# A change to a kernel

A Trainium2 kernel in raw Bass. Each change is traced through the code before it is run; then its result is given, and at the end why.

## The inputs

From the reference program:

~~~python
kernel_name = 'mk_decoder_preln_d1_seqx_r4_af1ab0'
~~~

The reference program's inputs, by name, type and shape:

~~~text
x: float32 [2, 512, 1024]
ctx_4096: float32 [2, 1024, 1024]
L0_attn_w_qkv: float32 [1536, 1024]
L0_attn_b_qkv: float32 [1536]
L0_attn_w_o: float32 [1024, 1024]
L0_attn_b_o: float32 [1024]
L0_xattn_x1_scale: float32 [1]
L0_xattn_x1_zp: float32 [1]
L0_xattn_x2_scale: float32 [1]
L0_xattn_x2_zp: float32 [1]
L0_ffn_W_org: float32 [1024, 1024]
L0_ffn_lora_down: float32 [8, 1024, 64]
L0_ffn_lora_up: float32 [8, 64, 1024]
L0_ffn_lora_keys: float32 [8, 128]
L0_ffn_Wq: float32 [128, 1024]
~~~

## The kernel

This version passes the check below. Parts that the changes do not touch are left out, as marked.

~~~python
from contextlib import ExitStack
import concourse.bass as bass
from concourse import mybir
F32 = mybir.dt.float32
F32R = mybir.dt.float32r
BF16 = mybir.dt.bfloat16
I32 = mybir.dt.int32
ALU = mybir.AluOpType
ACT = mybir.ActivationFunctionType
AX_X = mybir.AxisListType.X
P = 128
B, S, D = 2, 512, 1024
HD = 32
NH, NKV = 32, 8
GROUP = NH // NKV
NT = S // P
KD = D // P
CHUNKS = NKV // 2
QW = 2 * GROUP * HD
KW = 2 * HD
CW = QW + 2 * KW
NW = 512
NN = D // NW
# ... lines 24 to 26 left out
KCTX = 1024 // P
# ... lines 28 to 32 left out
ROUND = 12582912.0
HALF_RANGE = 128.0
W_SLOTS = 8
STAGE_SLOTS = 4
# ... lines 37 to 40 left out
DMA_LATENCY = 2000
# ... lines 42 to 45 left out
class Program:
# ... lines 47 to 54 left out
    def issue(self, engine, call, after=(), signal=None, by=1, n=NW):
        at = self.clock[engine]
        for token in after:
            if token is None:
                continue
            at = max(at, self.time[token])
            name, value = token
            if self.waited[engine].get(name, 0) < value:
                self.waited[engine][name] = value
                self.queue[engine].append(("wait", name, value))
        self.queue[engine].append(("do", call, signal, by))
        fixed, per_column = COST[engine]
        self.clock[engine] = done = at + fixed + per_column * n
        if engine == "sync":
            self.clock[engine] = at + fixed
            self.dma_clock = max(self.dma_clock, at) + per_column * n
            done = self.dma_clock + DMA_LATENCY
        if signal is None:
            return None
        assert self.owner.setdefault(signal, engine) == engine
        self.value[signal] = self.value.get(signal, 0) + by
        token = signal, self.value[signal]
        self.time[token] = done + SIGNAL[engine]
        return token
# ... lines 79 to 87 left out
def decoder_layer(nc, x, ctx_kv, w_qkv, b_qkv, w_o, b_o, w_org, lora_down, lora_up, keys, w_q,
                  quant, rope, ident, ident_b, mask_b, out):
    prog = Program()
    with ExitStack() as stack:
        def sb(name, shape, dt=F32):
            return stack.enter_context(nc.sbuf_tensor(name, shape, dt))
        def bank(name):
            return stack.enter_context(nc.psum_tensor(name, [P, 512], F32))
        act_t = [sb(f"act_t{i}", [P, 2, KD, S], F32R) for i in range(3)]
        NORM_T, ATTN_T, FFN_T, LORA_T = (0, 2), (1, 0), (1, 0), (2, 1)
        def quantised_t(b, k):
            return act_t[1][:, 0, k, :] if b == 0 else act_t[2][:, k // 4, 4 + k % 4, :]
        xres = sb("xres", [P, NT, D])
        xnorm = sb("xnorm", [P, 2, D])
        w_hi = sb("w_hi", [P, W_SLOTS, NW], F32R)
        w_lo = sb("w_lo", [P, W_SLOTS, NW], F32R)
        stage = sb("stage", [P, STAGE_SLOTS, NW])
# ... lines 105 to 112 stand in the diff
        prob = prob_all[:, 0:P_SLOTS, :]
        prob_t = prob_all[:, P_SLOTS:P_SLOTS + PROBT_SLOTS, :]
        residual = [xres, prob_all[:, 0:NT * D // S, :].rearrange("p (t a) c -> p t (a c)", t=NT)]
        neg_max = sb("neg_max", [P, 2, NT * GROUP])
        row_sum = sb("row_sum", [P, 2, NT * GROUP])
        inv_sum = sb("inv_sum", [P, NT * GROUP])
# ... lines 119 to 133 stand in the diff
        mean_var = sb("mean_var", [P, NT, 2])
        ln_s = sb("ln_s", [P, 4, NT])
        ln_i = sb("ln_i", [P, 2, NT], I32)
        tok_sum = sb("tok_sum", [P, NT, KD])
        mean_t = sb("mean_t", [P, KD])
        mean_r = sb("mean_r", [P, KD, 2], F32R)
        route = sb("route", [P, 2])
        query_w = rope_tmp[:, 0, :]
        soft = sb("soft", [P, 4])
        coef = sb("coef", [P, 2, E])
# ... lines 144 to 148 left out
        misc_bank = bank("misc")
        ready = {}
        issue = prog.issue
        for name in ["misc", "xnorm0", "xnorm1", "bias", "dense0", "dense1", "pv", "inv_wide",
# ... lines 153 to 157 left out
        take = ready.pop
        streams = {}
        single = []
        PRIORITY = {"single": 0, "values": 1, "turn": 2, "heads": 3, "score": 3, "norm": 4, "normed": 4,
                    "invert": 0, "fetch": 5, "start": 6, "bias": 5, "prepare": 5, "dense": 6}
        def add(stream, engines, needs, fn):
            streams.setdefault(stream, []).append((engines, needs, fn))
        def then(engines, needs, fn):
            single.append((engines, needs, fn))
        def order_steps():
            while True:
                best = None
                heads = [(name, steps[0]) for name, steps in streams.items() if steps]
                heads += [("single", step) for step in single]
                for name, step in heads:
                    engines, needs, _ = step
                    if any(k not in ready for k in needs):
                        continue
                    at = max([prog.time.get(ready[k], 0.0) for k in needs] + [0.0])
                    for engine in engines:
                        free = prog.clock[engine]
                        start = max(free, at)
                        if name in ATTENTION and at <= free + SLACK:
                            start = free
                        if engine != "tensor" and len(engines) > 1:
                            start += WORK.get((engine, len(engines)), 0)
                        key = (start, PRIORITY[name])
                        if best is None or key < best[0]:
                            best = (key, name, step, engine)
# ... lines 187 to 197 left out
        def copy(engine, dst, src, after, name, n):
            if engine == "scalar":
                return issue(engine, lambda e: e.activation(dst, src, ACT.Copy), after=after,
                             signal=f"a_{name}", n=n)
            return issue(engine, lambda e: e.tensor_copy(dst, src), after=after,
                         signal=f"{engine[0]}_{name}", n=n)
        def offset(engine, dst, src, after, name, n):
            if engine == "scalar":
                return issue(engine, lambda e: e.activation(dst, src, ACT.Copy, bias=-(ROUND + HALF_RANGE)),
                             after=after, signal=f"a_{name}", n=n)
            return issue(engine, lambda e: e.tensor_scalar(dst, src, -(ROUND + HALF_RANGE), None, ALU.add),
                         after=after, signal=f"v_{name}", n=n / 2)
        def subtract(engine, dst, a, b, after, name, n):
            return issue(engine, lambda e: e.tensor_tensor(dst, a, b, ALU.subtract), after=after,
                         signal=f"{engine[0]}_{name}", n=n)
        def load(dst, src, name):
            ready[name] = issue("sync", lambda e: e.dma_start(dst, src), signal=f"dma_{name}", by=16)
        def load_constants():
            load(rope_sb[:, :, :, :], rope.rearrange("(t p) a j -> p t a j", p=P), "rope")
            load(identb_sb[:, :], ident_b, "identb")
            load(mask_sb[:, :], mask_b, "mask")
            load(keys_sb[:, :], keys, "keys")
            load(quant_sb[:, :], quant.to_broadcast([P, 4]), "quant")
# ... lines 221 to 232 stand in the diff
            p = len(pieces)
            pieces.append((kind, source, width))
            s, slot = p % STAGE_SLOTS, f"w{p % W_SLOTS}"
            raw = stage[:, s, 0:width]
            dst = raw if len(source.shape) == 2 else raw.rearrange("p (a c) -> p a c", a=source.shape[1])
            hi, lo = slot_hi(p, 0, width), slot_lo(p, 0, width)
            def fetch(_):
                ready[("landed", p)] = issue("sync", lambda e: e.dma_start(dst, source), n=width,
                                             after=[take(f"stage{s}")], signal=f"dma_stage{s}", by=16)
            def round_off(engine):
                ready[("hi", p)] = copy(engine, hi, raw, [ready[("landed", p)], take(slot)], "whi", width)
                then(["vector", "gpsimd"], [("hi", p)], rest)
            def rest(engine):
                ready[("piece", p)] = ready[f"stage{s}"] = subtract(
                    engine, lo, raw, hi.bitcast(F32), [ready[("hi", p)], ready[("landed", p)]], "wlo", width)
            def scale_low(_):
                ready[("scaled", p)] = scale_clip_low(raw, 2, width, [ready[("landed", p)], ready["quant_sb"]], "qctx")
                then(["vector"], [("scaled", p)], high_round)
            def high_round(_):
                ready[("rounded", p)] = clip_high_round(raw, width, [ready[("scaled", p)]], "qctx")
                then(["vector", "scalar"], [("rounded", p), slot], centre)
            def centre(engine):
                after = [ready[("rounded", p)], take(slot)]
                ready[("piece", p)] = ready[f"stage{s}"] = offset(engine, hi, raw, after, "qctx", width)
            add("fetch", ["sync"], [f"stage{s}"], fetch)
            if kind == "split":
                add("prepare", ["scalar"], [("landed", p), slot], round_off)
            else:
                add("prepare", ["scalar"], [("landed", p), "quant_sb"], scale_low)
# ... lines 262 to 266 left out
        def scale_clip_low(raw, which, n, after, name):
            return issue("scalar", lambda e: e.activation(
                raw, raw, ACT.Relu, bias=quant_sb[:, which + 1:which + 2], scale=inv_scale[:, which:which + 1]),
                after=after, signal=f"a_{name}", n=n)
        def clip_high_round(raw, n, after, name):
            return issue("vector", lambda e: e.tensor_scalar(raw, raw, 255.0, ROUND, ALU.min, ALU.add),
                         after=after, signal=f"v_{name}", n=n / 2)
        def ln_step(call, after=(), n=1):
            return issue("vector", call, after=after, signal="v_ln", n=n)
        def norm_stats(src, t, key, after):
            ln_step(lambda e: e.bn_stats(stats[:, t % 2, 0, :], src[:, 0:512]),
                    after + [ready.get(("stats_free", t % 2))], 512)
            token = ln_step(lambda e: e.bn_stats(stats[:, t % 2, 1, :], src[:, 512:1024]), (), 512)
            ready[("stats_free", t % 2)] = ready[(key, 0)] = ln_step(
# ... lines 281 to 284 left out
            chain = [lambda e: e.tensor_scalar(ve, var, EPS, None, ALU.add),
                     lambda e: e.tensor_scalar(bits, ve.bitcast(I32), 1, None, ALU.logical_shift_right),
                     lambda e: e.tensor_scalar(guess, bits, -1.0, RSQRT_SEED, ALU.mult, ALU.add),
                     lambda e: e.tensor_scalar(vh, ve, -0.5, None, ALU.mult)]
            for i in range(3):
                g = guess.bitcast(F32) if i == 0 else y
                chain.append(lambda e, g=g: e.scalar_tensor_tensor(tmp, g, vh, g, ALU.mult, ALU.mult))
                chain.append(lambda e, g=g: e.scalar_tensor_tensor(y, tmp, 1.5, g, ALU.add, ALU.mult))
            def link(i):
                def run(_):
                    ready[(key, i + 1)] = ln_step(chain[i], [ready[(key, i)]])
                    if i + 1 < len(chain):
                        link(i + 1)
                    else:
                        ready[key] = ready[(key, i + 1)]
                then(["vector"], [(key, i)], run)
            link(0)
        def norm_apply(src, dst, t, after):
            return ln_step(lambda e: e.tensor_scalar(dst, src, mean_var[:, t, 0:1], ln_s[:, 2, t:t + 1],
                                                     ALU.subtract, ALU.mult), after, D)
        def layer_norm(b, t, needs, key, then_what):
            slot = f"xnorm{t % 2}"
            def measure(_):
                norm_stats(residual[b][:, t, :], t, (key, "root"), [ready[k] for k in needs])
                then(["vector"], [slot, (key, "root")], apply)
            def apply(_):
                ready[key] = norm_apply(residual[b][:, t, :], xnorm[:, t % 2, :], t,
# ... lines 312 to 318 stand in the diff
                after = [ready[k] for k in needs] + [take(bank), ready["ident"]]
# ... lines 320 to 340 stand in the diff
        tiles_begun = [0]
        def gemm(name, count, kts, width, pids, moving_is_weight, act, needs, finish, finish_needs=lambda n: [],
                 engine="vector", passes=3, sum_first=False,
                 keep_first=False):
            tiles = ([-1] if sum_first else []) + list(range(count))
            for n in tiles:
                turn = tiles_begun[0] % 2
                tiles_begun[0] += 1
                bank, dst = f"dense{turn}", dense_bank[turn]
                for k in range(kts):
                    p = pids[k]
                    if n < 0:
                        pairs = [(ones_r[:, :], slot_hi(p, 0, width))]
# ... lines 354 to 362 left out
                    def multiply(_, n=n, k=k, p=p, pairs=pairs, bank=bank, dst=dst):
                        after = [ready[("piece", p)]] + [ready[x] for x in needs(n, k)]
                        if k == 0:
                            after.append(take(bank))
# ... lines 367 to 374 left out
                        if k == kts - 1:
                            ready[(name, n, "sum")] = token
                            then([engine], [(name, n, "sum")] + finish_needs(n),
                                 lambda _: finish(n, dst, token, bank))
                    add("dense", ["tensor"], [("piece", p)] + list(needs(n, k)) + ([bank] if k == 0 else []),
                        multiply)
        def halves_of(region):
            return lambda t, half: [region[:, part, 4 * half:4 * half + 4, t * P:(t + 1) * P] for part in range(2)]
        def norm_inputs(b):
            for t in range(NT):
                key = ("normed1", b, t)
# ... lines 386 to 391 left out
                for half in range(2):
                    bank, psum = (f"probt{half}", probt_bank[half]) if b == 0 else ("misc", misc_bank)
                    add("normed", ["tensor"], [key, bank], transpose_half(
                        xres[:, t, :], halves_of(act_t[NORM_T[b]]), t, half, [key], 2, bank, psum,
                        ("norm1", b, t, half), ("xres_free", b, t) if half else None))
        def load_x(b, t, free, key, res=xres):
# ... lines 398 to 417 left out
        def project(n):
# ... lines 419 to 428 left out
            def finish(t, src, token, bank):
                dst = qkv[:, buf, t, :]
                done = issue("vector", lambda e: e.tensor_tensor(dst, src[:, 0:CW], bias[:, :], ALU.add),
# ... lines 432 to 436 left out
                def turn_both(_):
                    ready[("qkv", n, t)] = rotate(buf, t, QW, 2, rotate(buf, t, 0, 2 * GROUP, done))
                then(["gpsimd"], [("biased", n, t), "rope"], turn_both)
            src_t = act_t[NORM_T[b]]
            gemm(("project", n), NT, KD, CW, pids, True,
                 lambda t, k, part: src_t[:, part, k, t * P:(t + 1) * P],
                 lambda t, k: [("norm1", b, t, k // 4)] + (slot_read if k == KD - 1 else []), finish,
                 lambda t: [("bias", n)] + slot_read)
        def out_project(b):
            res = residual[b]
            free = [("xres_free", 1, t) for t in range(NT)] if b == 0 else [("pv", groups - 1, NT - 1)]
            for t in range(NT):
                then(["sync"], free, lambda _, t=t: load_x(
                    b, t, [ready[k] for k in free], ("x_again", b, t), res))
            def load_bo(_):
                ready[("bo", b)] = issue("sync", lambda e: e.dma_start(xnorm[:, 0, :], b_o.to_broadcast([P, D])),
                                         after=[take("xnorm0")], signal="dma_bo", by=16, n=D)
                for t in range(NT):
                    then(["gpsimd"], [("bo", b), ("x_again", b, t)], lambda _, t=t: add_bo(t))
            def add_bo(t):
                ready[("x_bias", b, t)] = issue("gpsimd", lambda e: e.tensor_tensor(
                    res[:, t, :], res[:, t, :], xnorm[:, 0, :], ALU.add),
                    after=[ready[("bo", b)], ready[("x_again", b, t)]], signal="g_xbias", n=D)
                if all(("x_bias", b, t) in ready for t in range(NT)):
                    ready["xnorm0"] = ready[("x_bias", b, t)]
            then(["sync"], ["xnorm0"] + free, load_bo)
            src_t = act_t[ATTN_T[b]]
            for nb in range(NN):
                pids = [add_piece("split", w_o[k * P:(k + 1) * P, nb * NW:(nb + 1) * NW], NW)
                        for k in range(KD)]
                def finish(t, src, token, bank, nb=nb):
                    dst = residual[b][:, t, nb * NW:(nb + 1) * NW]
                    ready[("attended", b, t, nb)] = ready[bank] = issue(
                        "vector", lambda e: e.tensor_tensor(dst, src[:, :], dst, ALU.add),
                        after=[token, ready[("x_bias", b, t)]], signal="v_res")
                    if nb == NN - 1:
                        layer_norm(b, t, [("attended", b, t, nb)], ("plain2", b, t), lambda: quantise_tile(b, t))
                gemm(("out", b, nb), NT, KD, NW, pids, True,
                     lambda t, k, part: src_t[:, part, k, t * P:(t + 1) * P],
                     lambda t, k: [("attn", b, k)], finish, lambda t: [("x_bias", b, t)])
        def quantise_tile(b, t):
            tile = xnorm[:, t % 2, :]
            def first(_):
# ... lines 480 to 487 stand in the diff
            dst = halves_of(act_t[FFN_T[b]])
            if which == 2 and b == 1:
                def dst(t, half):
                    return act_t[2][:, half, 4:8, t * P:(t + 1) * P], None
# ... lines 492 to 536 stand in the diff
                        for k in range(KCTX)]
                first, ctx_sum = pids[0], slot_lo(pids[0], 0, NW)
                def finish(t, src, token, bank, nb=nb, first=first, ctx_sum=ctx_sum):
                    if t < 0:
                        ready[("ctx_sum", b, nb)] = ready[bank] = issue("vector", lambda e: e.tensor_scalar(
                            ctx_sum, src[:, :], shift[:, 1:2], None, ALU.mult),
                            after=[token, ready["quant_sb"]], signal="v_cross")
                        return
                    done = issue("vector", lambda e: e.scalar_tensor_tensor(
                        src[:, :], src[:, :], row_corr[:, t:t + 1], ctx_sum, ALU.add, ALU.add),
                        after=[token, ready[("row_corr", b, t)], ready[("ctx_sum", b, nb)]], signal="v_cross")
                    if t == NT - 1:
                        ready[f"w{first % W_SLOTS}"] = done
                    dst = residual[b][:, t, nb * NW:(nb + 1) * NW]
                    ready[("cross", b, t, nb)] = ready[bank] = issue(
                        "vector", lambda e: e.scalar_tensor_tensor(
                            dst, src[:, :], scale12[:, 0:1], dst, ALU.mult, ALU.add),
                        after=[done], signal="v_cross")
                    if nb == NN - 1:
                        layer_norm(b, t, [("cross", b, t, nb)], ("normed3", b, t), lambda: transposes(b, t, 3))
                gemm(("cross", b, nb), NT, KCTX, NW, pids, True,
                     lambda t, k, part: quantised_t(b, k)[:, t * P:(t + 1) * P],
                     lambda t, k: ["ones"] + ([("norm2", b, t, k // 4)] if t >= 0 else []), finish,
                     lambda t, nb=nb: [] if t < 0 else [("row_corr", b, t), ("ctx_sum", b, nb)],
                     passes=1, sum_first=True, keep_first=True)
        def base_product(b):
            src_t = act_t[FFN_T[b]]
            for nb in range(NN):
                pids = [add_piece("split", w_org[k * P:(k + 1) * P, nb * NW:(nb + 1) * NW], NW)
                        for k in range(KD)]
                def finish(t, src, token, bank, nb=nb):
                    dst = residual[b][:, t, nb * NW:(nb + 1) * NW]
                    ready[("base", b, t, nb)] = ready[bank] = issue(
                        "vector", lambda e: e.tensor_tensor(dst, src[:, :], dst, ALU.add),
                        after=[token, ready[("normed3", b, t)]], signal="v_res")
                gemm(("base", b, nb), NT, KD, NW, pids, True,
                     lambda t, k, part: src_t[:, part, k, t * P:(t + 1) * P],
                     lambda t, k: [("norm3", b, t, k // 4)], finish)
        def lora_down_product(b):
            src_t, lora_t = act_t[FFN_T[b]], act_t[LORA_T[b]]
            wq_pieces = [add_piece("split", w_q.rearrange("(k p) c -> p k c", p=P)[:, 4 * j:4 * j + 4, :], NW)
                         for j in range(2)]
            def v(call, after=()):
# ... lines 580 to 586 stand in the diff
                ready[("mean_r", b)] = v(lambda e: e.tensor_tensor(
                    mean_r[:, :, 1], mean_t[:, :], mean_r[:, :, 0].bitcast(F32), ALU.subtract), [t])
            def query(_):
                free = take("misc")
                for k in range(KD):
                    p = wq_pieces[k // 4]
                    a = (k % 4) * P
                    for i, w in enumerate((slot_hi(p, a, a + P), slot_lo(p, a, a + P))):
                        token = issue("tensor", lambda e, k=k, i=i, w=w: e.matmul(
                            misc_bank[:, 0:2], w, mean_r[:, k, :], start=(k == 0 and i == 0),
                            stop=(k == KD - 1 and i == 1)),
                            after=[ready[("mean_r", b)], ready[("piece", p)], free], signal="t_small", n=60)
                    ready[f"w{p % W_SLOTS}"] = token
                ready[("query_sum", b)] = token
                then(["vector"], [("query_sum", b)], spread)
            def spread(_):
                t = v(lambda e: e.tensor_copy(route[:, :], misc_bank[:, 0:2]), [ready[("query_sum", b)]])
                ready["misc"] = t
                t = v(lambda e: e.tensor_scalar(route[:, 0:1], route[:, 0:1], route[:, 1:2], None, ALU.add),
# ... lines 606 to 608 left out
                then(["tensor"], [("query", b), "misc", "keys"], weigh)
            def weigh(_):
                token = issue("tensor", lambda e: e.matmul(misc_bank[:, 0:E], query_w, keys_sb[:, :],
                                                           start=True, stop=True),
                              after=[ready[("query", b)], ready["keys"], take("misc")], signal="t_small", n=60)
                t = v(lambda e: e.tensor_reduce(soft[:, 0:1], misc_bank[:, 0:E], AX_X, ALU.max, negate=True),
                      [token])
                t = v(lambda e: e.tensor_scalar(soft[:, 1:2], soft[:, 0:1], ROUTE_SCALE, None, ALU.mult), [t])
                t = ready["misc"] = issue("scalar", lambda e: e.activation(
                    coef[:, 0, :], misc_bank[:, 0:E], ACT.Exp, bias=soft[:, 1:2], scale=ROUTE_SCALE,
                    accum_out=soft[:, 2:3]), after=[t], signal="a_route", n=1)
                t = v(lambda e: e.reciprocal(soft[:, 3:4], soft[:, 2:3]), [t])
                t = v(lambda e: e.tensor_scalar(coef[:, 1, :], coef[:, 0, :], soft[:, 3:4], None, ALU.mult), [t])
# ... lines 622 to 628 stand in the diff
                hi, lo = lora_t[:, 0, m, :], lora_t[:, 1, m, :]
                c = coef_rows[:, m:m + 1]
                done = ready[("lora_hi", b, m)] = issue(
                    "scalar", lambda e: e.activation(hi, src[:, :], ACT.Copy, scale=c),
                    after=[token, ready[("coef", b)]], signal="a_lora")
                def rest(_):
                    ready[("lora", b, m)] = ready[bank] = issue("vector", lambda e: e.scalar_tensor_tensor(
                        lo, src[:, :], c, hi.bitcast(F32), ALU.mult, ALU.subtract), after=[done], signal="v_lora")
                then(["vector"], [("lora_hi", b, m)], rest)
            gemm(("down", b), KR, KD, ER, pids, False, lambda m, k, part: src_t[:, part, k, :],
                 lambda m, k: [("norm3", b, t, k // 4) for t in range(NT)], finish_down,
                 lambda m: [("coef", b)], "scalar")
        def lora_up_product(b, nb):
# ... lines 642 to 644 left out
            def finish(t, src, token, bank):
                dst = residual[b][:, t, nb * NW:(nb + 1) * NW]
                done = ready[("summed", b, t, nb)] = ready[bank] = issue(
                    "vector", lambda e: e.tensor_tensor(dst, src[:, :], dst, ALU.add),
                    after=[token, ready[("base", b, t, nb)]], signal="v_res")
                def store(_):
                    ready[("stored", b, t, nb)] = issue("sync", lambda e: e.dma_start(
                        out[b, t * P:(t + 1) * P, nb * NW:(nb + 1) * NW], dst),
                        after=[done], signal=f"dma_out{t}_{nb}", by=16)
                then(["sync"], [("summed", b, t, nb)], store)
# ... lines 655 to 657 left out
        def build_heads(gi, i):
            n, gl = divmod(gi, 2)
            buf = n % 2
            def split(name, parts, src, heads, dst, dst_free, key):
                slot = f"{name}_parts{i % 2}"
                shape = [P, heads, 2, HD]
                wide = src.rearrange("p (h d) -> p h d", d=HD).unsqueeze(2).to_broadcast(shape)
                if name == "q":
                    v4 = parts[:, i % 2, 0:heads, :, :].rearrange("p h (two part) d -> p h two part d", part=2)
                    hi, lo = v4[:, :, :, 0, :], v4[:, :, :, 1, :]
# ... lines 668 to 679 stand in the diff
                    then(["tensor"], [(key, "parts"), "misc"] + dst_free, turn)
                def turn(_):
# ... lines 682 to 691 stand in the diff
                    ready[key] = ready["misc"] = copy(
                        engine, dst, misc_bank[:, 0:heads * P].rearrange("p (h c) -> p h c", h=heads),
                        [ready[(key, "turned")]] + [ready[k] for k in dst_free], "heads", heads * P)
                add("heads", ["scalar"], [("qkv", n, i), slot] + dst_free, round_off)
            if gl == 0:
                split("k", k_parts, qkv[:, buf, i, QW:QW + KW], 2, k_t[:, buf, :, i * P:(i + 1) * P],
                      [("exp", gi - 3, NT - 1, GROUP - 1)] if n >= 2 else [], ("k_t", n, i))
            split("q", q_parts, qkv[:, buf, i, gl * P:(gl + 1) * P], GROUP, q_t[:, :, i * P:(i + 1) * P],
                  [("exp", gi - 1, i, GROUP - 1)] if gi else [], ("q_t", gi, i))
        def scores(gi, i, h):
            n, gl = divmod(gi, 2)
            buf, u, length = n % 2, (gi * NT + i) * GROUP + h, (i + 1) * P
            dst, col, s = score_bank[u % 2], i * GROUP + h, u % P_SLOTS
            bank, row = f"score{u % 2}", f"prob{s}"
            summed = [("inv_sum", gi - 2)] if gi >= 2 else []
            def multiply(_):
                issue("tensor", lambda e: e.matmul(dst[:, 0:length], q_t[:, h, i * P:length],
                                                   k_t[:, buf, gl, 0:length], start=True, stop=False),
                      after=[ready[("q_t", gi, i)], ready[("k_t", n, i)], take(bank)], n=length)
                ready[("score", u)] = issue("tensor", lambda e: e.matmul(
                    dst[:, length - P:length], identb_sb[:, :], mask_sb[:, :], start=False, stop=True),
                    after=[ready["identb"], ready["mask"]], signal="t_score", n=P)
                then(["vector"], [("score", u)], maximum)
            def maximum(_):
                ready[("max", u)] = issue("vector", lambda e: e.tensor_reduce(
                    neg_max[:, gi % 2, col:col + 1], dst[:, 0:length], AX_X, ALU.max, negate=True),
                    after=[ready[("score", u)]], signal="v_max", n=length)
                then(["scalar"], [("max", u), row] + summed, exponentials)
            def exponentials(_):
                ready[("exp", gi, i, h)] = ready[bank] = issue("scalar", lambda e: e.activation(
                    prob[:, s, 0:length], dst[:, 0:length], ACT.Exp, bias=neg_max[:, gi % 2, col:col + 1],
                    accum_out=row_sum[:, gi % 2, col:col + 1]),
                    after=[ready[("max", u)], take(row)] + [ready[k] for k in summed], signal="a_exp",
                    n=length + 100)
            add("score", ["tensor"], [("q_t", gi, i), ("k_t", n, i), bank, "identb", "mask"], multiply)
        def turn_probabilities(gi, i, h):
            u = (gi * NT + i) * GROUP + h
# ... lines 729 to 731 left out
            def turn(_):
                free = take(bank)
# ... lines 734 to 746 left out
        def values(gi, i):
# ... lines 748 to 750 left out
            def multiply(_):
                a = QW + KW + gl * HD
                free = [take("pv")] if i == 0 else []
# ... lines 754 to 764 left out
        def normalise(gi):
# ... lines 766 to 768 left out
            def invert(_):
                ready[("inv_sum", gi)] = issue("vector", lambda e: e.reciprocal(inv_sum[:, :], row_sum[:, gi % 2, :]),
                                               after=[ready[last], ready.get(("wide", gi - 1))], signal="v_inv", n=16)
                then(["scalar"], [("inv_sum", gi), "inv_wide"], spread)
            def spread(_):
                ready[("wide", gi)] = issue("scalar", lambda e: e.activation(
                    inv_wide[:, :, :, :].rearrange("p i h d -> p (i h) d"),
                    inv_sum[:, :].unsqueeze(2).to_broadcast([P, NT * GROUP, HD]), ACT.Copy),
                    after=[ready[("inv_sum", gi)], take("inv_wide")], signal="a_wide")
                then(["tensor"], [("wide", gi), "misc"], turn)
            def turn(_):
                free = take("misc")
                for i in range(NT):
                    t = issue("tensor", lambda e, i=i: e.transpose(
                        misc_bank[:, i * P:(i + 1) * P],
                        inv_wide[:, i, :, :].rearrange("p h d -> p (h d)"), ident_sb[:, :]),
                        after=[ready[("wide", gi)], free], signal="t_inv" if i == NT - 1 else None, n=2 * P)
                ready[("wide_t", gi)] = t
                then(["scalar"], [("wide_t", gi)], take_out)
            def take_out(_):
                ready[("inv_rows", gi)] = ready["misc"] = issue(
                    "scalar", lambda e: e.activation(attn, misc_bank[:, :], ACT.Copy),
                    after=[ready[("wide_t", gi)]], signal="a_inv")
                then(["vector"], [("inv_rows", gi), ("pv", gi, NT - 1)], multiply)
            def multiply(_):
                ready[("attn_out", gi)] = ready["pv"] = issue(
                    "vector", lambda e: e.tensor_tensor(attn, pv_bank[:, :], attn, ALU.mult),
                    after=[ready[("inv_rows", gi)], ready[("pv", gi, NT - 1)]], signal="v_attn")
                then(["scalar"], [("attn_out", gi)], round_off)
            def round_off(_):
                ready[("attn_hi", gi)] = issue("scalar", lambda e: e.activation(dst[:, 0, g, :], attn, ACT.Copy),
                                               after=[ready[("attn_out", gi)]], signal="a_attn")
                then(["vector", "gpsimd"], [("attn_hi", gi)], rest)
            def rest(engine):
                ready["inv_wide"] = ready[("attn", b, g)] = subtract(
                    engine, dst[:, 1, g, :], attn, dst[:, 0, g, :].bitcast(F32), [ready[("attn_hi", gi)]], "attn", 512)
            add("invert", ["vector"], [last] + [("wide", gi - 1)][:gi], invert)
        groups = B * NKV
        units = [(gi, i, h) for gi in range(groups) for i in range(NT) for h in range(GROUP)]
        for gi in range(groups):
            for i in range(NT):
                build_heads(gi, i)
                for h in range(GROUP):
                    scores(gi, i, h)
                    turn_probabilities(gi, i, h)
# ... lines 814 to 820 stand in the diff
        norm_inputs(0)
        for t in range(NT):
            then(["sync"], [("xres_free", 0, t)], lambda _, t=t: load_x(
                1, t, [ready[("xres_free", 0, t)]], ("x", 1, t)))
        norm_inputs(1)
        for n in range(6):
            project(n)
        out_project(0)
        project(6)
        cross_product(0)
# ... lines 831 to 839 left out
        for nb in range(NN):
            lora_up_product(1, nb)
        order_steps()
        final = [ready[("stored", b, t, nb)] for b in range(B) for t in range(NT) for nb in range(NN)]
# ... lines 844 to 862 left out
def kernel(x, ctx_4096, L0_attn_w_qkv, L0_attn_b_qkv, L0_attn_w_o, L0_attn_b_o, L0_xattn_x1_scale,
# ... lines 864 to 869 left out
    halves = np.concatenate([np.arange(0, HD, 2), np.arange(1, HD, 2)])
# ... lines 871 to 908 left out
~~~

## The check

Each version is built for the chip and then run in the instruction-level simulator with its race detector on. The run must end, and the outputs must be finite and agree with the reference within bounds. A version can fail by a data race, a semaphore race, a deadlock, NaN or inf, wrong values, a read of memory that it has not written, or a refusal by the build. The simulator fills memory that was never written with NaN and refuses most reads of bytes that still belong to an earlier tile. The race detector takes semaphore waits and drains, with what follows from them, as order. Queue order serves between TensorE's matmuls and transposes, except in the row-tile case below; on another engine it does not order a compute instruction's write after an earlier compute instruction's read, whatever the distance. It also counts as data races, when nothing orders them, two engines on one PSUM bank and 32-partition quadrant, reads included; two matmuls from different row tiles of one tiling mode into one bank and quadrant; and two Pool instructions in which different Q7 cores both read or both write the same 16 partitions, the cores being counted from each operand's start partition. A wait on an engine's compute instruction covers its earlier compute instructions. Most reads of SBUF or PSUM bytes last written under another tensor's name are refused, padding included.

## Change 1, to the kernel above

~~~diff
--- before.py
+++ after.py
@@ -105,8 +105,8 @@
         qkv = sb("qkv", [P, 2, NT, CW])
         bias = sb("bias", [P, CW])
         rope_tmp = sb("rope_tmp", [P, 4, QW // 2])
-        q_parts = sb("q_parts", [P, 2, GROUP, 4, HD])
-        k_parts = sb("k_parts", [P, 2, 2, 4, HD])
+        q_parts = sb("q_parts", [P, 2, GROUP, 4, HD], F32R)
+        k_parts = sb("k_parts", [P, 2, 2, 4, HD], F32R)
         q_t = sb("q_t", [P, GROUP, S], F32R)
         k_t = sb("k_t", [P, 2, 2, S], F32R)
         prob_all = sb("prob_all", [P, P_SLOTS + PROBT_SLOTS, S])
@@ -119,15 +119,16 @@
         inv_wide = sb("inv_wide", [P, NT, GROUP, HD])
         attn = inv_wide[:, :, :, :].rearrange("p i h d -> p (i h d)")
         rope_sb = sb("rope_sb", [P, NT, 4, HD // 2])
-        ident_sb = sb("ident_sb", [P, P])
+        ident_r = sb("ident_r", [P, P], F32R)
+        ident_sb = ident_r[:, :].bitcast(F32)
         identb_sb = sb("identb_sb", [P, P], BF16)
         mask_sb = sb("mask_sb", [P, P], BF16)
-        ones = sb("ones", [P, 1])
         ones_r = sb("ones_r", [P, P], F32R)
         keys_sb = sb("keys_sb", [P, E])
         quant_sb = sb("quant_sb", [P, 4])
         inv_scale = sb("inv_scale", [P, 4])
         shift = sb("shift", [P, 4])
+        shift_sum = sb("shift_sum", [P, 1])
         scale12 = sb("scale12", [P, 1])
         row_corr = sb("row_corr", [P, NT])
         stats = sb("stats", [P, 2, 2, 6])
@@ -221,12 +222,13 @@
             def work_out(_):
                 def const(call, after=()):
                     return issue("vector", call, after=after, signal="v_const", n=1)
-                const(lambda e: e.memset(ones[:, :], 1.0))
                 ready["ones"] = const(lambda e: e.memset(ones_r[:, :].bitcast(F32), 1.0))
                 const(lambda e: e.reciprocal(inv_scale[:, :], quant_sb[:, :]), [ready["quant"]])
                 const(lambda e: e.tensor_tensor(scale12[:, :], quant_sb[:, 0:1], quant_sb[:, 2:3], ALU.mult))
+                t = const(lambda e: e.tensor_scalar(
+                    shift[:, :], quant_sb[:, :], -1.0, HALF_RANGE, ALU.mult, ALU.add))
                 ready["quant_sb"] = const(lambda e: e.tensor_scalar(
-                    shift[:, :], quant_sb[:, :], -1.0, HALF_RANGE, ALU.mult, ALU.add))
+                    shift_sum[:, :], shift[:, 1:2], float(KCTX * P), None, ALU.mult), [t])
             then(["vector"], ["quant"], work_out)
         pieces = []
         def add_piece(kind, source, width):
@@ -312,7 +314,9 @@
                                         [take(slot), ready[(key, "root")]])
                 then_what()
             then(["vector"], needs, measure)
-        def transpose_half(src_tile, dst, t, half, needs, parts, bank, psum, done_key, read_key=None):
+        def transpose_half(src_tile, dst, t, half, needs, parts, bank, psum, done_key, read_key=None,
+                           sums=None):
+            kind = F32
             src = psum[:, :].rearrange("p (k c) -> p k c", k=4)
             hi, lo = dst(t, half)
             def turn(_):
@@ -320,21 +324,23 @@
                 for j in range(4):
                     k = 4 * half + j
                     token = issue("tensor", lambda e, j=j, k=k: e.transpose(
-                        psum[:, j * P:(j + 1) * P], src_tile[:, k * P:(k + 1) * P], ident_sb[:, :]),
-                        after=after, signal="t_xt" if j == 3 else None, n=P * 2)
+                        psum[:, j * P:(j + 1) * P].bitcast(kind), src_tile[:, k * P:(k + 1) * P].bitcast(kind),
+                        ident_r[:, :].bitcast(kind)), after=after, signal="t_xt" if j == 3 else None, n=P * parts)
                 ready[(done_key, "turned")] = token
                 if read_key:
                     ready[read_key] = token
                 then(["scalar"], [(done_key, "turned")], evacuate)
             def evacuate(engine):
-                take_out = copy if parts == 2 else offset
-                done = take_out(engine, hi, src, [ready[(done_key, "turned")]], "xt", 512)
+                done = copy(engine, hi, src, [ready[(done_key, "turned")]], "xt", 512)
                 if parts == 1:
                     ready[done_key] = ready[bank] = done
                 else:
                     ready[(done_key, "hi")] = done
                     then(["vector"], [(done_key, "hi")], rest)
             def rest(engine):
+                if sums:
+                    ready[(done_key, "sums")] = issue("vector", lambda e: e.tensor_reduce(sums[0], src, AX_X, ALU.add),
+                                                      after=[ready[(done_key, "turned")], sums[1]], signal="v_small")
                 ready[done_key] = ready[bank] = subtract(engine, lo, src, hi.bitcast(F32),
                                                          [ready[(done_key, "hi")]], "xt", 512)
             return turn
@@ -480,8 +486,20 @@
                 ready[("scaled2", b, t)] = scale_clip_low(tile, 0, D, [ready[("plain2", b, t)], ready["quant_sb"]], "qx")
                 then(["vector"], [("scaled2", b, t)], second)
             def second(_):
-                ready[("normed2", b, t)] = clip_high_round(tile, D, [ready[("scaled2", b, t)]], "qx")
+                ready[("rounded2", b, t)] = clip_high_round(tile, D, [ready[("scaled2", b, t)]], "qx")
+                then(["scalar"], [("rounded2", b, t)], third)
+            def third(_):
+                ready[("normed2", b, t)] = issue("scalar", lambda e: e.activation(
+                    tile, tile, ACT.Copy, bias=-(ROUND + HALF_RANGE),
+                    accum_out=row_corr[:, t:t + 1]),
+                    after=[ready[("rounded2", b, t)], ready.get(("cross", b - 1, t, NN - 1))],
+                    signal="a_qx", n=D)
+                then(["vector"], [("normed2", b, t)], correct)
                 transposes(b, t, 2)
+            def correct(_):
+                ready[("row_corr", b, t)] = issue("vector", lambda e: e.tensor_scalar(
+                    row_corr[:, t:t + 1], row_corr[:, t:t + 1], shift_sum[:, 0:1], shift[:, 3:4],
+                    ALU.add, ALU.mult), after=[ready[("normed2", b, t)]], signal="v_small", n=1)
             then(["scalar"], [("plain2", b, t)], first)
         def transposes(b, t, which):
             tile, slot = xnorm[:, t % 2, :], f"xnorm{t % 2}"
@@ -492,45 +510,11 @@
             normed = (f"normed{which}", b, t)
             for half in range(2):
                 bank, psum = ("misc", misc_bank) if b == 0 else (f"probt{half}", probt_bank[half])
-                then(["tensor"], [normed, bank], transpose_half(
+                sums = (tok_sum[:, t, 4 * half:4 * half + 4], ready.get(("mean", b - 1))) if which == 3 else None
+                needs = [normed, bank] + ([(f"norm{which}", b, t, 0, "turned")] if half else [])
+                then(["tensor"], needs, transpose_half(
                     tile, dst, t, half, [normed], 1 if which == 2 else 2, bank, psum,
-                    (f"norm{which}", b, t, half), (slot + "_read", half) if which == 3 or half == 0 else slot))
-            def quantised_sums(_):
-                free = take("misc")
-                for k in range(KD):
-                    token = issue("tensor", lambda e, k=k: e.matmul(
-                        misc_bank[:, 0:2], quantised_t(b, k)[:, t * P:(t + 1) * P], ones_r[:, 0:2],
-                        start=(k == 0), stop=(k == KD - 1)),
-                        after=[ready[("norm2", b, t, half)] for half in range(2)] + [free, ready["ones"]],
-                        signal="t_small" if k == KD - 1 else None, n=60)
-                ready[("row_sum2", b, t)] = token
-                then(["vector"], [("row_sum2", b, t)], correct)
-            def correct(_):
-                a = issue("vector", lambda e: e.tensor_scalar(
-                    row_corr[:, t:t + 1], shift[:, 1:2], float(KCTX * P), None, ALU.mult),
-                    after=[ready["quant_sb"], ready.get(("cross", b - 1, t, NN - 1))], signal="v_small", n=1)
-                a = issue("vector", lambda e: e.tensor_tensor(
-                    row_corr[:, t:t + 1], misc_bank[:, 0:1], row_corr[:, t:t + 1], ALU.add),
-                    after=[ready[("row_sum2", b, t)], a], signal="v_small", n=1)
-                ready["misc"] = a
-                ready[("row_corr", b, t)] = issue("vector", lambda e: e.tensor_tensor(
-                    row_corr[:, t:t + 1], row_corr[:, t:t + 1], shift[:, 3:4], ALU.mult),
-                    after=[a], signal="v_small", n=1)
-            def token_sums(_):
-                free = take("misc")
-                for k in range(KD):
-                    token = issue("tensor", lambda e, k=k: e.matmul(
-                        misc_bank[:, k:k + 1], tile[:, k * P:(k + 1) * P], ones[:, 0:1],
-                        start=True, stop=True), after=[ready[normed], free],
-                        signal="t_small" if k == KD - 1 else None, n=60)
-                ready[slot] = ready[("sums3", b, t)] = token
-                then(["vector"], [("sums3", b, t)], take_sums)
-            def take_sums(_):
-                ready[("tok_sum", b, t)] = ready["misc"] = issue("vector", lambda e: e.tensor_copy(
-                    tok_sum[:, t, :], misc_bank[:, 0:KD]),
-                    after=[ready[("sums3", b, t)], ready.get(("mean", b - 1))], signal="v_small", n=1)
-            halves = [(f"norm{which}", b, t, half) for half in range(2)]
-            then(["tensor"], halves + ["misc", "ones"], quantised_sums if which == 2 else token_sums)
+                    (f"norm{which}", b, t, half), slot if half else (f"norm{which}", b, t, 0, "turned"), sums))
         def cross_product(b):
             for nb in range(NN):
                 pids = [add_piece("quantise", ctx_kv[b, k * P:(k + 1) * P, nb * NW:(nb + 1) * NW], NW)
@@ -580,7 +564,7 @@
                 return issue("vector", call, after=after, signal="v_route", n=1)
             def mean(_):
                 t = v(lambda e: e.tensor_reduce(mean_t[:, :], tok_sum[:, :, :].rearrange("p t k -> p k t"),
-                                                AX_X, ALU.add), [ready[("tok_sum", b, t)] for t in range(NT)])
+                                                AX_X, ALU.add), [ready[("norm3", b, t, 1)] for t in range(NT)])
                 t = v(lambda e: e.tensor_scalar(mean_t[:, :], mean_t[:, :], 1.0 / S, None, ALU.mult), [t])
                 ready[("mean", b)] = t
                 t = v(lambda e: e.tensor_copy(mean_r[:, :, 0], mean_t[:, :]), [t])
@@ -622,7 +606,7 @@
                 pairs = coef[:, 1, :].rearrange("p (m two) -> p m two", two=2)
                 v(lambda e: e.tensor_copy(coef_rows[0:RANK, :], pairs[0:RANK, :, 0]), [t])
                 ready[("coef", b)] = v(lambda e: e.tensor_copy(coef_rows[RANK:P, :], pairs[RANK:P, :, 1]))
-            add("dense", ["vector"], [("tok_sum", b, t) for t in range(NT)] + [("qkv", B * CHUNKS - 1, NT - 1)], mean)
+            add("dense", ["vector"], [("norm3", b, t, 1) for t in range(NT)] + [("qkv", B * CHUNKS - 1, NT - 1)], mean)
             add("dense", ["tensor"], [("mean_r", b), "misc"] + [("piece", p) for p in wq_pieces], query)
             pids = [add_piece("split", lora_down[k * P:(k + 1) * P, :], ER) for k in range(KD)]
             def finish_down(m, src, token, bank):
@@ -668,12 +652,12 @@
                 else:
                     hi, lo = parts[:, i % 2, 0:heads, 0:2, :], parts[:, i % 2, 0:heads, 2:4, :]
                 def round_off(_):
-                    ready[(key, "hi")] = issue("scalar", lambda e: e.activation(hi.bitcast(F32R), wide, ACT.Copy),
+                    ready[(key, "hi")] = issue("scalar", lambda e: e.activation(hi, wide, ACT.Copy),
                                                after=[ready[("qkv", n, i)], take(slot)], signal="a_split",
                                                n=heads * 2 * HD)
                     then(["vector", "gpsimd"], [(key, "hi")], rest)
                 def rest(engine):
-                    ready[(key, "parts")] = subtract(engine, lo.bitcast(F32R), wide, hi, [ready[(key, "hi")]],
+                    ready[(key, "parts")] = subtract(engine, lo, wide, hi.bitcast(F32), [ready[(key, "hi")]],
                                                      "split", heads * 2 * HD)
                     if name == "q":
                         ready[("q_parts", gi, i)] = ready[(key, "parts")]
@@ -682,10 +666,10 @@
                     free = take("misc")
                     for h in range(heads):
                         token = issue("tensor", lambda e, h=h: e.transpose(
-                            misc_bank[:, h * P:(h + 1) * P],
-                            parts[:, i % 2, h, :, :].rearrange("p a d -> p (a d)"), ident_sb[:, :]),
+                            misc_bank[:, h * P:(h + 1) * P].bitcast(F32R),
+                            parts[:, i % 2, h, :, :].rearrange("p a d -> p (a d)"), ident_r[:, :]),
                             after=[ready[(key, "parts")], free, ready["ident"]],
-                            signal="t_heads" if h == heads - 1 else None, n=2 * P)
+                            signal="t_heads" if h == heads - 1 else None, n=P)
                     ready[slot] = ready[(key, "turned")] = token
                     then(["scalar", "vector"], [(key, "turned")], evacuate)
                 def evacuate(engine):
@@ -814,7 +798,11 @@
                 values(gi, i)
             normalise(gi)
         load_x(0, 0, [], ("x", 0, 0))
-        load(ident_sb[:, :], ident, "ident")
+        load(xnorm[:, 0, 0:P], ident, "raw_ident")
+        def take_ident(engine):
+            ready["ident"] = ready["xnorm0"] = copy(engine, ident_r[:, :], xnorm[:, 0, 0:P],
+                                                    [ready["raw_ident"], take("xnorm0")], "ident", P)
+        then(["scalar"], ["raw_ident"], take_ident)
         for t in range(1, NT):
             add("start", ["sync"], [], lambda _, t=t: load_x(0, t, [], ("x", 0, t)))
         add("start", ["sync"], [], lambda _: load_constants())
~~~

### Trace

1. The hunks, in order.
 - Tensors: `q_parts` and `k_parts` become F32R. `ident_r` (F32R) replaces the F32 identity, with `ident_sb` as its bitcast. `ones` goes and `shift_sum` [P,1] comes.
 - `work_out`: drops one memset and adds `shift_sum`, semaphore v_const.
 - `transpose_half`: bitcasts through `kind = F32`, adds a `sums` argument, always evacuates with `copy`, and adds a `tensor_reduce` from PSUM into `tok_sum`, semaphore v_small.
 - `quantise_tile`: adds `third` (scalar, in place on `xnorm`, `accum_out` into `row_corr`, semaphore a_qx) and `correct`.
 - `transposes`: drops `quantised_sums` and `token_sums`, chains half 1 behind half 0, and frees the slot at half 1.
 - `mean`: waits for `("norm3", b, t, 1)` instead of `tok_sum`.
 - Heads: parts are written and transposed as F32R through `misc_bank`.
 - Start: the identity goes by DMA into `xnorm[:, 0, 0:P]` and then through ScalarE into `ident_r`.

2. Space. `ones` leaves and `shift_sum` of the same shape arrives; the other tensors keep their bytes, so growth is nil.

3. `shift_sum`. `t` is the write of `shift`, and the new `tensor_scalar` waits on `[t]` before it reads `shift[:, 1:2]`. Its value is shift[1] * 1024, with KCTX*P = 8*128 = 1024. The token becomes `ready["quant_sb"]`. A later wait on it covers the earlier v_const instructions. This closes.

4. Row correction. The old form was (sum + 1024*shift1)*shift3. The new form is `row_corr, shift_sum, shift[:, 3:4], ALU.add, ALU.mult`, which is the same. The accumulator sums 1024 values of q-128, each an integer of magnitude at most 128, so the sum is exact in fp32. Does `correct` see `shift_sum`? It waits on `normed2` (a_qx). ScalarE reached that after waiting for `quant_sb` in `first`, so the order follows. For b=1 the write of `row_corr` by ScalarE waits for `("cross", 0, t, 1)`, issued after the read named `done`. That key exists by then, because the dense stream holds cross(0) ahead of the out_project(1) tiles whose last finish starts the norm. This closes.

5. In-place `third`. The rounded tile was written by VectorE under v_qx, and `third` waits on `rounded2`. The transposes wait on `normed2`. The offset has already been applied, so a plain `copy` to F32R yields integers, exactly held. `a_qx` keeps its single owner, scalar. Good.

6. Identity. Does anything read it before it exists? `transpose_half` takes `ready["ident"]`, while the steps in `norm_inputs` list only `[key, bank]` as needs. A missing key would stop the build. `raw_ident` is the second DMA on sync, right after x tile 0. `take_ident` is eligible from the start, at that DMA's modelled time. The first transpose needs x tile 0, two 512-column `bn_stats`, an aggregation, ten chain links and an apply. The scheduler picks the least start, and later fetches land after `raw_ident`. The COST lines are left out, so the times cannot be formed exactly, but the long chain makes an early transpose improbable. `xnorm0` is next taken by `load_bo`, which needs `xres_free` and waits on the a_ident token. No reader or writer of those bytes is left unordered.

7. Heads. `hi` and `lo` are F32R views written by an activation and a subtract, both rounding outputs. The transpose has F32R input, identity and output. The Trainium skill says a transpose writes the input dtype uncast. The subtract reads `hi.bitcast(F32)` after `(key, "hi")`. The evacuation reads `misc_bank` as F32, same tensor and same bytes. It raises no objection.

8. Half ordering. Half 0 sets `read_key` = `("norm3", b, t, 0, "turned")`, the flat tuple that half 1 needs. For b=0, half 1 also needs `misc`, returned by half 0's `rest`. For b=1 the banks are probt0 and probt1. Half 1's token frees the `xnorm` slot, and TensorE starts and completes these in program order, so half 0's read is covered. No cycle appears.

9. `tok_sum` values. `src` is [p, 4, 128] with feature on the partition and token on the column. Reducing X gives four sums, for k = 4*half .. 4*half+3, matching the removed product with ones. `mean` waits for `("norm3", b, t, 1)`. Each reduce is issued just before its subtract, and the base-product tiles ahead in the dense stream need both halves. The reuse guard `("mean", 0)` depends on the call order in left-out lines 831 to 839, so nothing rests on it.

10. Who else is on the bank while the reduce reads it? For norm3, b=0, t=0, half 0, the bank is `misc`. Four transposes end with t_xt value V. `evacuate` issues on ScalarE `copy(engine, hi, src, [ready[(done_key, "turned")]], ...)`, which waits t_xt >= V, reads all 512 columns of `misc` and increments a_xt. `rest` then issues on VectorE the reduce with `after=[ready[(done_key, "turned")], sums[1]]`, which is t_xt >= V and, for b=0, None.

11. Does `then(["vector"], [(done_key, "hi")], rest)` order them on the chip? The needs list only governs when the Python step is emitted. `issue` appends a wait solely for tokens in `after`. The a_xt token is in the `after` of the subtract, which comes behind the reduce in VectorE's queue. So the reduce may start as soon as the transposes finish, while ScalarE reads the same bank in the same four quadrants. The modelled clock that places `rest` later emits no semaphore.

12. Could an earlier VectorE wait cover it by accident? It would have to be a wait on a ScalarE increment issued at or after this exact copy, emitted between `evacuate` and `rest`. Nothing in the step creates one. There are 16 such reduces (2 b, 4 t, 2 halves), and every one would need that luck. The Trainium skill's PSUM page states that ScalarE reading against VectorE reading on one bank and quadrant raises PSUM_COLLISION, so two reads are no excuse. In the old `transpose_half`, VectorE had only the subtract on this bank, waiting for `hi`. This suspicion stands.

13. Remaining place: the bank's release. `ready[bank]` is the subtract's token, which waits for `hi` and comes after the reduce, so the next transpose into the bank is ordered behind both readers. The conflict is only between the copy and the reduce.

14. Weighing. The unordered pair of step 10 recurs for every norm3 half and is missed only if unrelated waits cover all 16. The identity key of step 6 is a weak possibility at build, and the `mean` guard rests on unseen order. The forecast is a PSUM bank conflict between the ScalarE copy and the VectorE `tensor_reduce`, reported as a data race.

Verdict before the run: it fails with a data race (chance of passing: 7 in 100).

### Result

The version failed with a data race.

~~~text
PsumBankConflict: PSUM bank conflict (core 0): Activation READ(misc) and the earlier DVE READ(misc) both use PSUM bank 7, partitions 0-31, and nothing orders them: the earlier instruction is DVE instruction #856 and engine Activation is only synchronized with DVE instructions through #846.
Prior Instruction I-4400 : DVE TensorReduce wait:S[t_xt]>=25 out=[dt.float32@tok_sum_set:[[32, 128], [1, 4]]] in=[dt.float32@misc_set:[[512, 128], [128, 4], [1, 128]]] op=AluOpType.add axis=AxisListType.X  update:S[v_small]++1
Current Instruction I-1995 : ACT Activation wait:S[t_xt]>=25 out=[dt.float32r@act_t1_set:[[8192, 128], [512, 4], [1, 128]]] in=[dt.float32@misc_set:[[512, 128], [1, 512]], 0, 1, 0] func=ActivationFunctionType.Copy  update:S[a_xt]++1
~~~

## Trying a fix

Steps 10 and 11 found this: DVE #856, I-4400, is the reduce into `tok_sum`, and Activation I-1995 is the `misc` copy. Both wait only for t_xt>=25; Activation is synchronized with DVE through #846. The reduce needs the copy's token.

~~~diff
--- before.py
+++ after.py
@@ -341,5 +341,5 @@
                 if sums:
                     ready[(done_key, "sums")] = issue("vector", lambda e: e.tensor_reduce(sums[0], src, AX_X, ALU.add),
-                                                      after=[ready[(done_key, "turned")], sums[1]], signal="v_small")
+                                                      after=[ready[(done_key, "hi")], sums[1]], signal="v_small")
                 ready[done_key] = ready[bank] = subtract(engine, lo, src, hi.bitcast(F32),
                                                          [ready[(done_key, "hi")]], "xt", 512)
~~~

The a_xt token follows the copy, which itself waited for the transposes, so the reduce comes after both. The wait only moves ahead of the one the subtract already had, so it adds no cycle and no space. The same line serves all 16 reduces. What remains is a hidden second fault, such as the `("mean", b - 1)` guard or the float32r head transposes; both look sound in the printed lines. Chance of passing: 85 in 100.

The patched version passed the check.

The run confirms that the one changed wait clears the reported conflict and that no second fault shows in the check; the patched version was not run on a chip. The patch cures the fault for all 16 reduces and gives up only the overlap of the reduce with the copy, which was the fault itself. The forecast called the `("mean", b - 1)` guard sound "in the printed lines", but its call order lies in left-out lines.

## Why change 1 failed

The rule that decides the case is in the check and on the PSUM page of the Trainium skill: two engines on one bank and quadrant conflict, reads included. In the version before, `token_sums` summed with matmuls and VectorE's `take_sums` waited for them; in `transpose_half`, the subtract waited for `hi`. The skill page measured ScalarE-read against VectorE-read as an error with wrong data, so a chip would be harmed whenever the reads overlap.

The trace in hindsight. The forecast was right, and by the reported cause. Steps 10 and 11 decided it, and they hold. Step 12 was too narrow: a wait on another engine's instruction that itself follows the copy would also have ordered the reduce, since the detector takes what follows from waits as order; the message shows that nothing ordered the reported pair. The tile named in step 10 agrees with the message: 16 norm1 halves and 8 norm2 halves for b=0 make 24 signals, so 25 is likely norm3, b=0, t=0, half 0. Step 6 rested on the left-out COST lines and step 9 on the unseen call order in the left-out block. The run got past the build, so the missing identity key of step 6 did not occur. The patched version leaves the `mean` guard as it was and passed, so the guard raised no fault in the check.

To carry over. When an access to a PSUM bank is added beside another engine's access to the same bank and quadrant, check that emitted waits order the two, directly or through other waits, in either direction, since a scheduling precondition emits no wait and two reads still collide.
